# A change to a kernel

A Trainium2 kernel in raw Bass. Each change is traced through the code before it is run; then its result is given, and at the end why.

## The inputs

The reference program's inputs, by name, type and shape:

~~~text
x: float32 [16, 512, 128]
adj: int32 [16, 512, 512]
L0_gnn_W: float32 [128, 128]
L0_gnn_a: float32 [1, 256]
L1_gnn_W: float32 [128, 128]
L1_gnn_a: float32 [256, 1]
L2_gnn_W_w: float32 [128, 128]
L2_gnn_W_b: float32 [128]
L2_gnn_ai_w: float32 [1, 128]
L2_gnn_ai_b: float32 [1]
L2_gnn_aj_w: float32 [1, 128]
L2_gnn_aj_b: float32 [1]
L3_gnn_adj: float32 [1]
L3_gnn_weight: float32 [4, 128, 128]
L3_gnn_bias: float32 [128]
~~~

## The kernel

This version passes the check below. Parts that the changes do not touch are left out, as marked.

~~~python
from contextlib import ExitStack
import concourse.bass as bass
from concourse import mybir
F32 = mybir.dt.float32
BF16 = mybir.dt.bfloat16
I32 = mybir.dt.int32
ALU = mybir.AluOpType
ACT = mybir.ActivationFunctionType
AX = mybir.AxisListType
P = 128
G = 16
N = 512
D = 128
C = N // P
REL = 4
EPS = 1e-5
SLOPE = 0.2
R_MAX = 5.5e34
TINY = 1e-37
LAYERS = 3
UNROLL = 4
S1, S2, DEG = 129, 130, 131
LOOP0, LOOP1 = 1, 13
TILT, FULL, BIAS, Z, RZ = 3, 4, 5, 6, 7
class Item:
    def __init__(self, l, g, r):
        self.l, self.g, self.r, self.b = l, g, r % 4, r % 2
        self.done = g + (G * l + 1)
        self.of_layer = g + 1
def item(n):
    return Item(n // G, n % G, n % G) if n >= 0 else None
def build(nc, x, adj, adj_rows, w0, w0t, a0, w1, w1t, a1, w2, w2t, a2, b2, ab2, w3, b3, out):
    ctx = ExitStack()
    with ctx:
        def sb(name, shape, dt=F32):
            return ctx.enter_context(nc.sbuf_tensor(name, shape, dt))
        def pb(name, shape, dt=F32):
            return ctx.enter_context(nc.psum_tensor(name, shape, dt))
        sems = {}
        def sem(name):
            if name not in sems:
                sems[name] = ctx.enter_context(nc.semaphore(name))
            return sems[name]
        X = sb("X", [P, G, C, D])
        MT = sb("MT", [P, G, C, N], BF16)
# ... lines 46 to 50 left out
        x_cur = sb("x_cur", [P, 2, C, D])
# ... lines 52 to 64 left out
        PT = sb("PT", [P, 2, C, N])
        col_tmp = sb("col_tmp", [P, 2, 8, C])
        residual = sb("residual", [P, 2, C, D])
# ... lines 68 to 70 left out
        y = sb("y", [P, 2, C, D])
        elu_exp = sb("elu_exp", [P, C, D])
        stats = sb("stats", [P, C, 6])
        mean_var = sb("mean_var", [P, 2, C, 2])
        var_eps = sb("var_eps", [P, 2, C])
        rstd = sb("rstd", [P, 2, C])
        split = sb("split", [P, 4, 3, C, D], BF16)
        rest = sb("rest", [P, C, D])
        ident = sb("ident", [P, P])
        ones_bf = sb("ones_bf", [P, 1], BF16)
        col_sum = sb("col_sum", [P, 2, C])
        count = sb("count", [P, 2, C])
        flag_own = sb("flag_own", [P, 2])
# ... lines 84 to 100 left out
        xT_ps = pb("xT_ps", [P, N])
# ... lines 102 to 105 left out
        smax_ps = h_ps[:, 0:2, 132:196]
        block = ctx.enter_context(nc.Block())
        def pipeline(eng, slot, first, layers):
            last = first + G * layers
            n = first - 3
            while n <= last:
                if n >= first and n % G == LOOP0:
                    l = n // G
                    with eng.Fori(LOOP0, LOOP1 - UNROLL + 1, UNROLL) as i:
                        for u in range(UNROLL):
                            slot(lambda k, u=u: Item(l, i + (u + k), LOOP0 + u + k + 4), None)
                    n += LOOP1 - LOOP0
                else:
                    slot(lambda k, n=n: item(n + k) if first <= n + k < last else None, n)
                    n += 1
        def halves(it):
            return it.of_layer + (G if it.l == 2 else 0)
        def landed(it):
            return 16 * (it.g // 4 + 1) if isinstance(it.g, int) else it.g * 4 + (16 - 4 * it.r)
        def settle(eng):
            eng.wait_ge(sem("ready"), 1)
        def not_binary(eng):
            eng.wait_ge(sem("flag"), 1)
            return eng.value_load(flag_int[0:1, 0:1], min_val=0, max_val=1) > 0
        @block.sync
        def _(sp):
            for l, (w, wb, a) in enumerate(((w0t, w0, a0), (w1, w1t, a1), (w2t, w2, a2))):
                sp.dma_start(wx[:, l, 0:D], w).then_inc(sem("w_in"), 16)
                sp.dma_start(w_back[:, l, :], wb).then_inc(sem("w_in"), 16)
                sp.dma_start(a_cols[:, l, :], a).then_inc(sem("w_in"), 16)
            sp.dma_start(bias2_col[:, :], b2.rearrange("(p o) -> p o", o=1)).then_inc(sem("w_in"), 16)
            sp.dma_start(bias2[:, :], b2.partition_broadcast(P)).then_inc(sem("w_in"), 16)
            sp.dma_start(ab2_sb[:, :], ab2.partition_broadcast(P)).then_inc(sem("w_in"), 16)
            def load(it):
                settle(sp)
                if not isinstance(it.g, int) or it.g >= 2:
                    sp.wait_ge(sem("mask"), it.of_layer - 2)
                    sp.wait_ge(sem("flag_sum"), it.of_layer - 2)
                sp.dma_start(adj_in[:, it.b, :, :], adj[it.g, :, :, :]).then_inc(sem(f"adj_in{it.r}"), 16)
            for n in range(4):
                sp.dma_start(X[:, 4 * n:4 * n + 4, :, :], x[4 * n:4 * n + 4, :, :, :].rearrange("g p c d -> p g c d"))\
                    .then_inc(sem(f"x_in{n}"), 16)
                load(item(n))
            sp.dma_start(w_rel[:, :, :], w3.rearrange("r d o -> d r o")).then_inc(sem("w_late"), 16)
            sp.dma_start(bias3[:, :], b3.partition_broadcast(P)).then_inc(sem("w_late"), 16)
            with sp.Fori(4, G - UNROLL + 1, UNROLL) as i:
                for u in range(UNROLL):
                    load(Item(0, i + u, u))
            with sp.If(not_binary(sp)):
                with sp.Fori(0, G) as g:
                    settle(sp)
                    sp.wait_ge(sem("rebuild_taken"), g + 1)
                    sp.dma_start(adj_in[:, 0, :, :], adj[g, :, :, :]).then_inc(sem("rebuild_in"), 16)
                    sp.dma_start(adj_in[:, 1, :, :], adj_rows[g, :, :, :]).then_inc(sem("rebuild_in"), 16)
                with sp.Fori(0, G) as g:
                    settle(sp)
                    sp.wait_ge(sem("rel_adj_free"), g + 1)
                    sp.dma_start(adj_in[:, 0, :, :], adj[g, :, :, :]).then_inc(sem("rel_adj_in"), 16)
                with sp.Fori(0, G) as g:
                    settle(sp)
                    sp.wait_ge(sem("rel_x_new"), g + 2)
                    sp.dma_start(out[g, :, :, :], X[:, g, :, :]).then_inc(sem("rel_out"), 16)
                sp.wait_ge(sem("rel_out"), 16 * G)
            with sp.Else():
                with sp.Fori(0, G) as g:
                    settle(sp)
                    sp.wait_ge(sem("x_new"), g + (G * LAYERS + 1))
                    sp.dma_start(out[g, :, :, :], X[:, g, :, :]).then_inc(sem("out"), 16)
                sp.wait_ge(sem("out"), 16 * G)
        W_IN = 16 * 12
        @block.gpsimd
        def _(pool):
            pool.memset(ident[:], 0.0).then_inc(sem("ident_zero"), 1)
            pool.wait_ge(sem("ident_zero"), 1)
            pool.affine_select(out=ident[:], in_=ident[:], compare_op=ALU.not_equal, fill=1.0, base=0,
                               pattern=[[-1, P]], channel_multiplier=1).then_inc(sem("ident"), 1)
            pool.memset(neg_half[:], -0.5)
            pool.memset(eps_tile[:], EPS)
            pool.memset(minus_one[:], -1.0).then_inc(sem("pool_const"), 1)
            pool.wait_ge(sem("pool_const"), 1)
            def copy_x(it):
                if it.l == 0:
                    for quarter in range(4) if not isinstance(it.g, int) or it.g >= 4 else (0,):
                        pool.wait_ge(sem(f"x_in{quarter}"), 16)
                else:
                    pool.wait_ge(sem("x_new"), it.done - G)
                if not isinstance(it.g, int) or it.l > 0 or it.g >= 2:
                    pool.wait_ge(sem("xT_ps"), it.done - 2)
                pool.tensor_copy(x_cur[:, it.b, :, :], X[:, it.g, :, :]).then_inc(sem("x_cur"), 1)
            def mean_and_residual(it):
                xg = X[:, it.g, :, :]
                settle(pool)
                if not isinstance(it.g, int) or it.l > 0 or it.g >= 2:
                    pool.wait_ge(sem("y_sum"), it.done - 2)
                if it.l in (0, 2):
                    pool.wait_ge(sem("h_mean"), halves(it))
                    if it.l == 0:
                        pool.wait_ge(sem("empty_row"), it.of_layer)
                    pool.tensor_tensor(mean_term[:, it.b, :, :],
                                       h_mean[:, it.b, :].unsqueeze(1).broadcast_to([P, C, D]),
                                       empty_row[:, it.g, :].unsqueeze(2).broadcast_to([P, C, D]),
                                       ALU.mult).then_inc(sem("mean_raw"), 1)
                    settle(pool)
                    pool.wait_ge(sem("mean_raw"), halves(it))
                if it.l == 0:
                    pool.tensor_tensor(residual[:, it.b, :, :], xg, mean_term[:, it.b, :, :],
                                       ALU.add).then_inc(sem("residual"), 1)
                    return
                if it.l == 2:
                    pool.tensor_tensor(mean_term[:, it.b, :, :], mean_term[:, it.b, :, :],
                                       bias2[:, :].unsqueeze(1).broadcast_to([P, C, D]),
                                       ALU.add).then_inc(sem("mean_term"), 1)
                pool.tensor_tensor(residual[:, it.b, :, :], xg, minus_one[:, :].unsqueeze(2).broadcast_to([P, C, D]),
                                   ALU.add).then_inc(sem("residual"), 1)
            def scale_h(it):
                pool.wait_ge(sem("rz_col"), it.of_layer)
                pool.wait_ge(sem("att"), it.done - 2)
                pool.tensor_tensor(h_scaled[:, it.b, :, :], hx[:, it.r, :, 1:1 + D],
                                   col_tmp[:, it.b, RZ, :].unsqueeze(2).broadcast_to([P, C, D]),
                                   ALU.mult).then_inc(sem("h_scaled"), 1)
            def rsqrt(b, mean_var_sem, names, done):
                pool.wait_ge(mean_var_sem, done)
                pool.tensor_tensor(var_eps[:, b, :], mean_var[:, b, :, 1], eps_tile[:], ALU.add)\
                    .then_inc(sem(names[0]), 1)
                pool.wait_ge(sem(names[0]), done)
                pool.tensor_tensor(rstd[:, b, :], var_eps[:, b, :], neg_half[:], ALU.pow)\
                    .then_inc(sem(names[1]), 1)
            def attention_slot(at, n):
                if at(3):
                    copy_x(at(3))
                if at(1) and at(1).l == 1:
                    scale_h(at(1))
                if at(1):
                    mean_and_residual(at(1))
                if at(-1):
                    rsqrt(at(-1).b, sem("mean_var"), ("var_eps", "rstd"), at(-1).done)
            def relation_slot(at, n):
                if at(3):
                    copy_x(at(3))
                if at(1):
                    it = at(1)
                    settle(pool)
                    pool.wait_ge(sem("y_sum"), it.done - 2)
                    pool.tensor_tensor(residual[:, it.b, :, :], X[:, it.g, :, :],
                                       bias3[:, :].unsqueeze(1).broadcast_to([P, C, D]),
                                       ALU.add).then_inc(sem("residual"), 1)
                if at(-1):
                    rsqrt(at(-1).b, sem("mean_var"), ("var_eps", "rstd"), at(-1).done)
            pipeline(pool, attention_slot, 0, LAYERS)
            pool.wait_ge(sem("w_late"), 32)
            with pool.If(not_binary(pool)):
                with pool.Fori(0, G) as g:
                    pool.wait_ge(sem("x_new"), g + (G * 2 + 1))
                    pool.wait_ge(sem("rel_x_new"), g + 1)
                    pool.tensor_copy(x_cur[:, 0, :, :], X[:, g, :, :]).then_inc(sem("rel_x_cur"), 1)
                    pool.tensor_tensor(residual[:, 0, :, :], X[:, g, :, :],
                                       bias3[:, :].unsqueeze(1).broadcast_to([P, C, D]),
                                       ALU.add).then_inc(sem("rel_residual"), 1)
                    rsqrt(0, sem("rel_mean_var"), ("rel_var_eps", "rel_rstd"), g + 1)
            with pool.Else():
                pipeline(pool, relation_slot, G * LAYERS, 1)
        @block.tensor
        def _(pe):
            pe.wait_ge(sem("w_in"), W_IN)
            for l in range(LAYERS):
# ... lines 271 to 276 left out
            def transpose_x(x_sem, done, b):
                pe.wait_ge(x_sem, done)
                for c in range(C):
                    last = pe.transpose(xT_ps[:, c * P:(c + 1) * P], x_cur[:, b, c, :], ident[:])
                return last
            def next_transpose(it):
                if not isinstance(it.g, int) or it.l > 0 or it.g >= 1:
                    pe.wait_ge(sem("xT"), it.done - 1)
                transpose_x(sem("x_cur"), it.done, it.b).then_inc(sem("xT_ps"), 1)
            def project(it):
                pe.wait_ge(sem("xT"), it.done)
                if it.l < LAYERS:
                    if not isinstance(it.g, int) or it.l > 0 or it.g >= 1:
                        pe.wait_ge(sem("hx"), it.done - 1)
                        pe.wait_ge(sem("smax"), it.done - 1)
                elif not isinstance(it.g, int) or it.g >= 1:
                    pe.wait_ge(sem("split_rest"), it.of_layer - 1)
                if it.l == 0:
                    pe.wait_ge(sem("mask"), it.of_layer)
                for c in range(C):
                    lhsT = xT[:, it.b, c * P:(c + 1) * P]
                    if it.l < LAYERS:
                        last = pe.matmul(h_ps[:, c, 0:130], lhsT, wx[:, it.l, :], start=True, stop=True)
                    else:
                        last = pe.matmul(h_ps[:, c, 0:D], lhsT, w_rel[:, 0, :], start=True, stop=True)
                if it.l in (0, 2):
                    for e in range(2):
                        last = pe.matmul(h_mean_ps[:, e, :], x_sum[:, it.b:it.b + 1].broadcast_to([P, P]),
                                         wx[:, it.l, e * 64:(e + 1) * 64], start=True, stop=True)
                if it.l == 0:
                    for ic in range(C):
                        for jc in range(C):
                            last = pe.matmul(h_ps[:, ic, 130:131], MT[:, it.g, jc, ic * P:(ic + 1) * P],
                                             ones_bf[:, 0:1], start=(jc == 0), stop=(jc == C - 1))
                last.then_inc(sem("h_ps"), 1)
# ... lines 312 to 342 left out
            def attention_slot(at, n):
                if at(1):
                    spread_rows(at(1))
                if at(2):
                    project(at(2))
                if n == G - 2:
                    pe.wait_ge(sem("flag_own"), 1)
                    pe.wait_ge(sem("xT"), at(2).done)
                    pe.transpose(xT_ps[:, 0:P], flag_own[:, 0:1].broadcast_to([P, P]), ident[:])\
                        .then_inc(sem("flag_ps"), 1)
                    pe.wait_ge(sem("flag_max"), 1)
                if at(3):
                    next_transpose(at(3))
                if at(0):
                    attend(at(0), (0, 1))
                if at(2):
                    spread_max(at(2))
                if at(0):
                    attend(at(0), (2, 3))
# ... lines 362 to 370 left out
            def relation_slot(at, n):
                if at(2):
                    project(at(2))
                if at(3):
                    next_transpose(at(3))
                if at(0):
                    it = at(0)
                    pe.wait_ge(sem("split"), it.of_layer)
                    pe.wait_ge(sem("y_sum"), it.done - 2)
                    relate(o_ps[it.b], it.g, it.r, True, True).then_inc(sem("att"), 1)
            pipeline(pe, attention_slot, 0, LAYERS)
            pe.wait_ge(sem("w_late"), 32)
            pe.wait_ge(sem("y_sum"), G * LAYERS)
# ... lines 384 to 399 left out
        def _(act):
# ... lines 401 to 406 left out
                act.wait_ge(sem("xT_ps"), it.done)
# ... lines 408 to 411 left out
            def take_h(it):
                act.wait_ge(sem("h_ps"), it.done)
                if it.l == LAYERS:
                    act.copy(split[:, it.r, 0, :, :], h_ps[:, :, 0:D]).then_inc(sem("split_hi"), 1)
                    return
                if it.l in (0, 2):
                    if not isinstance(it.g, int) or it.l > 0 or it.g >= 2:
                        act.wait_ge(sem("mean_raw"), halves(it) - 2)
                    act.activation(h_mean[:, it.b, :].rearrange("p (e d) -> p e d", e=2), h_mean_ps, ACT.Copy,
                                   scale=1.0 / N).then_inc(sem("h_mean"), 1)
                width = 131 if it.l == 0 else 130
                act.copy(hx[:, it.r, :, 1:1 + width], h_ps[:, :, 0:width]).then_inc(sem("hx"), 1)
            def node_factors(it):
                act.wait_ge(sem("shifts"), halves(it))
                for f, (s, scale) in enumerate(((S1, 1 - SLOPE), (S2, 1.0), (S2, SLOPE))):
                    last = act.activation(factors_raw[:, it.b, f, :], hx[:, it.r, :, s], ACT.Exp,
                                          scale=scale, bias=shifts[:, it.b, f:f + 1])
                last.then_inc(sem("factors_raw"), 1)
            def edges(it, cs):
# ... lines 431 to 441 left out
                for c in cs:
                    if it.l == 1:
                        act.wait_ge(sem("edge_lin"), (it.of_layer - 1) * C + (c + 1))
                        act.activation(edge[:, c, :], edge[:, c, :], ACT.Exp, bias=col_tmp[:, it.b, BIAS, c:c + 1],
                                       scale=col_tmp[:, it.b, FULL, c:c + 1]).then_inc(sem("edge"), 1)
                    else:
                        if not isinstance(it.g, int) or it.l > 0 or it.g >= 1:
                            act.wait_ge(sem("PT"), (it.done - 2) * C + (c + 1))
                        act.activation(edge[:, c, :], rows_ps[:], ACT.Relu, bias=neg_d[:, it.b, c:c + 1],
                                       scale=factors[:, it.b, 1, c:c + 1]).then_inc(sem("edge"), 1)
            def elu(it):
                if it.l == 1:
                    act.wait_ge(sem("att"), it.done)
                    src = o_ps[it.b][:, :, 1:1 + D]
                else:
                    act.wait_ge(sem("y_lin"), it.of_layer)
                    src = y[:, it.b, :, :]
                act.wait_ge(sem("y_sum"), it.done - 1)
                act.activation(elu_exp[:, :, :], src, ACT.Exp).then_inc(sem("elu_exp"), 1)
            def flag(it):
                act.wait_ge(sem(f"adj_in{it.r}"), landed(it))
                if not isinstance(it.g, int) or it.g >= 1:
                    act.wait_ge(sem("flag_sum"), it.of_layer - 1)
                act.activation(square_out[:, :], adj_in[:, it.b, :, :].rearrange("p c i -> p (c i)"), ACT.Square,
                               bias=minus_half[:, 0:1], accum_out=flag_sum[:, it.g, :])\
                    .then_inc(sem("flag_sum"), 1)
            def attention_slot(at, n):
                if at(-1) and at(-1).l == 1:
                    elu(at(-1))
                if at(1):
                    edges(at(1), (0, 1))
                if at(2):
                    take_h(at(2))
                if at(-1) and at(-1).l == 2:
                    elu(at(-1))
                if at(1):
                    edges(at(1), (2, 3))
                if at(3):
                    take_xT(at(3))
                if at(3) and at(3).l == 0:
                    flag(at(3))
                if at(2) and at(2).l in (0, 2):
                    node_factors(at(2))
            def relation_slot(at, n):
                if at(2):
                    take_h(at(2))
                if at(3):
                    take_xT(at(3))
                if at(2):
                    it = at(2)
                    act.wait_ge(sem("split_rest"), it.of_layer)
                    act.copy(split[:, it.r, 1, :, :], rest[:, :, :]).then_inc(sem("split_mid"), 1)
            pipeline(act, attention_slot, 0, LAYERS)
            with act.If(not_binary(act)):
                with act.Fori(0, G) as g:
                    act.wait_ge(sem("rel_xT_ps"), g + 1)
                    act.copy(xT[:, 0, :], xT_ps[:]).then_inc(sem("rel_xT"), 1)
                    for r in range(REL):
                        act.wait_ge(sem("rel_h_ps"), g * REL + (r + 1))
                        act.copy(split[:, 0, 0, :, :], h_ps[:, :, 0:D]).then_inc(sem("rel_split_hi"), 1)
                        act.wait_ge(sem("rel_split_rest"), g * REL + (r + 2))
                        act.copy(split[:, 0, 1, :, :], rest[:, :, :]).then_inc(sem("rel_split_mid"), 1)
            with act.Else():
                pipeline(act, relation_slot, G * LAYERS, 1)
        @block.vector
        def _(dve):
            dve.memset(minus_half[:], -0.5)
            dve.memset(ones_bf[:], 1.0).then_inc(sem("ready"), 1)
            dve.memset(shift_add[:], 0.0)
            for f, value in enumerate((1 - SLOPE, -1.0, -SLOPE)):
                dve.memset(shift_k[:, f:f + 1], value)
            dve.memset(hx[:, :, :, 0:1], 1.0).then_inc(sem("ones"), 1)
            dve.wait_ge(sem("wa"), 1)
            dve.tensor_tensor(b2_ab[:, :], b2_a[:, :], ab2_sb[:, :], ALU.add).then_inc(sem("b2_ab"), 1)
            dve.wait_ge(sem("b2_ab"), 1)
            dve.wait_ge(sem("ones"), 1)
            dve.tensor_scalar(shift_add[:, 2, 0:1], b2_ab[:, 0:1], b2_ab[:, 1:2], 1 - SLOPE, ALU.add,
                              ALU.mult).then_inc(sem("shift_add"), 1)
            dve.wait_ge(sem("shift_add"), 1)
            def mask(it):
                dve.wait_ge(sem(f"adj_in{it.r}"), landed(it))
                dve.tensor_scalar(MT[:, it.g, :, :], adj_in[:, it.b, :, :], 0, None, ALU.not_equal)\
                    .then_inc(sem("mask"), 1)
            def own_max(it):
                dve.wait_ge(sem("hx"), it.done)
                if it.l == 0:
                    dve.tensor_scalar(empty_row[:, it.g, :], hx[:, it.r, :, DEG], 0.0, None, ALU.is_equal)\
                        .then_inc(sem("empty_row"), 1)
                s = S1 if it.l == 1 else S2
                dve.tensor_reduce(smax_own[:, it.b:it.b + 1], hx[:, it.r, :, s], AX.X, ALU.max)\
                    .then_inc(sem("smax_own"), 1)
            def node_shifts(it):
                dve.wait_ge(sem("smax_ps"), it.done)
                dve.tensor_reduce(smax[:, it.b:it.b + 1], smax_ps, AX.XY, ALU.max).then_inc(sem("smax"), 1)
                dve.wait_ge(sem("smax"), it.done)
                if it.l in (0, 2):
                    dve.scalar_tensor_tensor(out=shifts[:, it.b, :], in0=shift_k[:, :],
                                             scalar=smax[:, it.b:it.b + 1], in1=shift_add[:, it.l, :],
                                             op0=ALU.mult, op1=ALU.add).then_inc(sem("shifts"), 1)
                    return
                r = hx[:, it.r, :, S2]
                t = col_tmp[:, it.b, :, :]
                dve.tensor_scalar(t[:, 0, :], r, smax[:, it.b:it.b + 1], -1.0, ALU.add, ALU.mult)\
                    .then_inc(sem("neg_z"), 1)
                dve.tensor_scalar(t[:, TILT, :], r, -(1 - SLOPE), None, ALU.mult).then_inc(sem("tilt"), 1)
                dve.wait_ge(sem("neg_z"), it.of_layer)
                dve.scalar_tensor_tensor(out=t[:, 1, :], in0=t[:, 0, :], scalar=SLOPE, in1=t[:, 0, :],
                                         op0=ALU.mult, op1=ALU.min).then_inc(sem("neg_m"), 1)
                dve.wait_ge(sem("neg_m"), it.of_layer)
                dve.tensor_tensor(t[:, 2, :], t[:, 1, :], r, ALU.add).then_inc(sem("r_minus_m"), 1)
            def node_factors(it):
                dve.wait_ge(sem("factors_raw"), halves(it))
                dve.tensor_scalar(factors[:, it.b, :, :], factors_raw[:, it.b, :, :], R_MAX, TINY, ALU.min,
                                  ALU.max).then_inc(sem("factors"), 1)
                dve.wait_ge(sem("factors"), halves(it))
                dve.tensor_scalar(neg_d[:, it.b, :], factors[:, it.b, 2, :], -1.0, None, ALU.mult)\
                    .then_inc(sem("neg_d"), 1)
            def column_terms(it):
                t = col_tmp[:, it.b, :, :]
                dve.tensor_scalar(t[:, FULL, :], empty_col[:, it.g, :], -1.0, 1.0, ALU.mult, ALU.add)\
                    .then_inc(sem("col_full"), 1)
                dve.wait_ge(sem("col_full"), it.of_layer)
                dve.wait_ge(sem("r_minus_m"), it.of_layer)
                dve.tensor_tensor(t[:, BIAS, :], t[:, 2, :], t[:, FULL, :], ALU.mult).then_inc(sem("col_bias"), 1)
                dve.wait_ge(sem("rows_taken"), it.of_layer)
                for c in range(C):
                    dve.scalar_tensor_tensor(out=edge[:, c, :], in0=q_rows[:, 1, :], scalar=t[:, TILT, c:c + 1],
                                             in1=q_rows[:, 0, :], op0=ALU.add, op1=ALU.max)\
                        .then_inc(sem("edge_lin"), 1)
            def weights(it, cs):
                if cs[0] == 0 and (not isinstance(it.g, int) or it.l > 0 or it.g >= 2):
                    dve.wait_ge(sem("att"), it.done - 2)
                for c in cs:
                    dve.wait_ge(sem("edge"), (it.done - 1) * C + (c + 1))
                    m = MT[:, it.g, c, :]
                    if it.l == 1:
                        dve.scalar_tensor_tensor(out=PT[:, it.b, c, :], in0=m, scalar=empty_col[:, it.g, c:c + 1],
                                                 in1=edge[:, c, :], op0=ALU.max, op1=ALU.mult,
                                                 accum_out=col_tmp[:, it.b, Z, c:c + 1]).then_inc(sem("PT"), 1)
                    else:
                        extra = dict(accum_out=col_sum[:, it.b, c:c + 1]) if it.l == 0 else {}
                        dve.scalar_tensor_tensor(out=PT[:, it.b, c, :], in0=edge[:, c, :],
                                                 scalar=factors[:, it.b, 2, c:c + 1], in1=m, op0=ALU.add,
                                                 op1=ALU.mult, **extra).then_inc(sem("PT"), 1)
            def column_sums(it):
                dve.wait_ge(sem("PT"), it.done * C)
                if it.l == 0:
                    dve.tensor_scalar(empty_col[:, it.g, :], col_sum[:, it.b, :], 0.0, None, ALU.is_equal)\
                        .then_inc(sem("empty_col"), 1)
                elif it.l == 1:
                    t = col_tmp[:, it.b, :, :]
                    dve.tensor_scalar(t[:, Z, :], t[:, Z, :], TINY, None, ALU.max).then_inc(sem("z_col"), 1)
                    dve.wait_ge(sem("z_col"), it.of_layer)
                    dve.reciprocal(t[:, RZ, :], t[:, Z, :]).then_inc(sem("rz_col"), 1)
            def take_out(it):
                o = o_ps[it.b]
                dve.wait_ge(sem("att"), it.done)
                if it.l in (0, 2):
                    dve.tensor_scalar(z_row[:, it.b, :], o[:, :, 0], TINY, None, ALU.max).then_inc(sem("z_row"), 1)
                    dve.wait_ge(sem("z_row"), halves(it))
                    dve.reciprocal(rz_row[:, it.b, :], z_row[:, it.b, :]).then_inc(sem("rz_row"), 1)
                    dve.wait_ge(sem("rz_row"), halves(it))
                    if it.l == 0:
                        dve.wait_ge(sem("residual"), it.done)
                    else:
                        dve.wait_ge(sem("mean_term"), it.of_layer)
                    add = residual if it.l == 0 else mean_term
                    for c in range(C):
                        last = dve.scalar_tensor_tensor(out=y[:, it.b, c, :], in0=o[:, c, 1:1 + D],
                                                        scalar=rz_row[:, it.b, c:c + 1], in1=add[:, it.b, c, :],
                                                        op0=ALU.mult, op1=ALU.add)
                    last.then_inc(sem("y_sum" if it.l == 0 else "y_lin"), 1)
                elif it.l == 1:
                    add_elu(it, o[:, :, 1:1 + D])
                else:
                    dve.wait_ge(sem("residual"), it.done)
                    dve.tensor_tensor(y[:, it.b, :, :], o[:, :, 1:1 + D], residual[:, it.b, :, :],
                                      ALU.add).then_inc(sem("y_sum"), 1)
            def add_elu(it, lin):
                dve.wait_ge(sem("elu_exp"), it.done - G)
                dve.wait_ge(sem("residual"), it.done)
                dve.scalar_tensor_tensor(out=elu_exp[:, :, :], in0=elu_exp[:, :, :], scalar=1.0,
                                         in1=residual[:, it.b, :, :], op0=ALU.min,
                                         op1=ALU.add).then_inc(sem("elu_low"), 1)
                dve.wait_ge(sem("elu_low"), it.done - G)
                dve.scalar_tensor_tensor(out=y[:, it.b, :, :], in0=lin, scalar=0.0, in1=elu_exp[:, :, :],
                                         op0=ALU.max, op1=ALU.add).then_inc(sem("y_sum"), 1)
            def moments(b, y_sem, stats_sem, done, name):
                dve.wait_ge(y_sem, done)
                for c in range(C):
                    last = dve.bn_stats(stats[:, c, :], y[:, b, c, :])
                last.then_inc(stats_sem, 1)
                settle(dve)
                dve.wait_ge(stats_sem, done)
                for c in range(C):
                    last = dve.bn_aggr(mean_var[:, b, c, :], stats[:, c, :])
                last.then_inc(sem(name), 1)
            def normalize(b, g, rstd_sem, done, name):
                dve.wait_ge(rstd_sem, done)
                for c in range(C):
                    last = dve.tensor_scalar(X[:, g, c, :], y[:, b, c, :], mean_var[:, b, c, 0:1],
                                             rstd[:, b, c:c + 1], ALU.subtract, ALU.mult)
                last.then_inc(sem(name), 1)
            def rebuild_masks():
                dve.wait_ge(sem("h_ps"), G)
                dve.wait_ge(sem("residual"), G)
                dve.sem_inc(sem("rebuild_taken"), 1)
                with dve.Fori(0, G) as g:
                    dve.wait_ge(sem("rebuild_in"), g * 32 + 32)
                    binary = square_out[:, :].rearrange("p (c i) -> p c i", c=C)
                    for side, empty in enumerate((empty_col, empty_row)):
                        if side:
                            dve.wait_ge(sem("rebuild_count"), g * 2 + 1)
                            dve.wait_ge(sem("rebuild_copied"), g + 1)
                        mark = dve.tensor_scalar(binary, adj_in[:, side, :, :], 0, None, ALU.is_gt)
                        mark.then_inc(sem("rebuild_taken" if side else "rebuild_mask"), 1)
                        if side:
                            dve.wait_ge(sem("rebuild_taken"), g + 2)
                        else:
                            dve.wait_ge(sem("rebuild_mask"), g + 1)
                            dve.tensor_copy(MT[:, g, :, :], binary).then_inc(sem("rebuild_copied"), 1)
                        dve.tensor_reduce(count[:, side, :], binary, AX.X, ALU.add).then_inc(sem("rebuild_count"), 1)
                        dve.wait_ge(sem("rebuild_count"), g * 2 + (side + 1))
                        dve.tensor_scalar(empty[:, g, :], count[:, side, :], 0.0, None, ALU.is_equal)\
                            .then_inc(sem("rebuild_done"), 1)
                dve.wait_ge(sem("rebuild_done"), 2 * G)
            def attention_slot(at, n):
                if n == G - 1:
                    with dve.If(not_binary(dve)):
                        rebuild_masks()
                if at(-1):
                    take_out(at(-1))
                if at(1) and at(1).l == 1:
                    column_terms(at(1))
                if at(3) and at(3).l == 0:
                    mask(at(3))
                if at(1):
                    weights(at(1), (0, 1))
                if at(2):
                    own_max(at(2))
                if at(-1) and at(-1).l == 2:
                    add_elu(at(-1), y[:, at(-1).b, :, :])
                if at(1):
                    weights(at(1), (2, 3))
                    column_sums(at(1))
                if at(2):
                    node_shifts(at(2))
                if at(-1):
                    moments(at(-1).b, sem("y_sum"), sem("stats"), at(-1).done, "mean_var")
                if at(2) and at(2).l in (0, 2):
                    node_factors(at(2))
                if at(-1):
                    normalize(at(-1).b, at(-1).g, sem("rstd"), at(-1).done, "x_new")
                if n == G - 3:
                    dve.wait_ge(sem("flag_sum"), G)
                    dve.tensor_reduce(flag_own[:, 0:1], flag_sum[:, :, 0], AX.X, ALU.max).then_inc(sem("flag_own"), 1)
                    dve.wait_ge(sem("flag_ps"), 1)
                    dve.tensor_reduce(flag_own[:, 1:2], xT_ps[:, 0:P], AX.X, ALU.max).then_inc(sem("flag_max"), 1)
                    dve.wait_ge(sem("flag_max"), 1)
                    dve.tensor_scalar(flag_int[:, :], flag_own[:, 1:2], 0.25 * C * N, None, ALU.is_gt)\
                        .then_inc(sem("flag"), 1)
            def relation_slot(at, n):
                if at(-1):
                    take_out(at(-1))
                if at(2):
                    it = at(2)
                    dve.wait_ge(sem("split_hi"), it.of_layer)
                    if not isinstance(it.g, int) or it.g >= 1:
                        dve.wait_ge(sem("split"), it.of_layer - 1)
                    dve.tensor_tensor(rest[:, :, :], h_ps[:, :, 0:D], split[:, it.r, 0, :, :], ALU.subtract)\
                        .then_inc(sem("split_rest"), 1)
                if at(-1):
                    moments(at(-1).b, sem("y_sum"), sem("stats"), at(-1).done, "mean_var")
                if at(2):
                    dve.wait_ge(sem("split_mid"), it.of_layer)
                    dve.tensor_tensor(split[:, it.r, 2, :, :], rest[:, :, :], split[:, it.r, 1, :, :], ALU.subtract)\
                        .then_inc(sem("split"), 1)
                if at(-1):
                    normalize(at(-1).b, at(-1).g, sem("rstd"), at(-1).done, "x_new")
            pipeline(dve, attention_slot, 0, LAYERS)
            with dve.If(not_binary(dve)):
                dve.sem_inc(sem("rel_adj_free"), 1)
                dve.sem_inc(sem("rel_x_new"), 1)
                dve.sem_inc(sem("rel_split_rest"), 1)
                with dve.Fori(0, G) as g:
                    dve.wait_ge(sem("rel_adj_in"), g * 16 + 16)
                    for r in range(REL):
# ... lines 729 to 742 left out
                        dve.tensor_tensor(y[:, 0, :, :], o_ps[0][:, :, 1:1 + D],
                                          residual[:, 0, :, :] if r == 0 else y[:, 0, :, :], ALU.add)\
                            .then_inc(sem("rel_total" if r == REL - 1 else "rel_sum"), 1)
                    dve.wait_ge(sem("rel_mask"), g * REL + REL)
                    dve.sem_inc(sem("rel_adj_free"), 1)
                    moments(0, sem("rel_total"), sem("rel_stats"), g + 1, "rel_mean_var")
                    normalize(0, g, sem("rel_rstd"), g + 1, "rel_x_new")
            with dve.Else():
                pipeline(dve, relation_slot, G * LAYERS, 1)
def kernel(x, adj, L0_gnn_W, L0_gnn_a, L1_gnn_W, L1_gnn_a, L2_gnn_W_w, L2_gnn_W_b, L2_gnn_ai_w, L2_gnn_ai_b,
           L2_gnn_aj_w, L2_gnn_aj_b, L3_gnn_adj, L3_gnn_weight, L3_gnn_bias):
    import numpy as np
    import concourse.bacc as bacc
# ... lines 756 to 772 left out
    args = [nc.dram_tensor(name, a.shape, mybir.dt.from_np(a.dtype), kind="ExternalInput").ap()
            for name, a in arrays.items()]
    out = nc.dram_tensor("out", (G, P, C, D), F32, kind="ExternalOutput").ap()
# ... lines 776 to 779 left out
~~~

## The check

Each version is built for the chip and then run in the instruction-level simulator with its race detector on. The run must end, and the outputs must be finite and agree with the reference within bounds. A version can fail by a data race, a semaphore race, a deadlock, NaN or inf, wrong values, a read of memory that it has not written, or a refusal by the build. The simulator fills memory that was never written with NaN and refuses most reads of bytes that still belong to an earlier tile. The race detector takes semaphore waits and drains, with what follows from them, as order. Queue order serves between TensorE's matmuls and transposes, except in the row-tile case below; on another engine it does not order a compute instruction's write after an earlier compute instruction's read, whatever the distance. It also counts as data races, when nothing orders them, two engines on one PSUM bank and 32-partition quadrant, reads included; two matmuls from different row tiles of one tiling mode into one bank and quadrant; and two Pool instructions in which different Q7 cores both read or both write the same 16 partitions, the cores being counted from each operand's start partition. A wait on an engine's compute instruction covers its earlier compute instructions. Most reads of SBUF or PSUM bytes last written under another tensor's name are refused, padding included.

## Change 1, to the kernel above

~~~diff
--- before.py
+++ after.py
@@ -20,7 +20,7 @@
 LAYERS = 3
 UNROLL = 4
 S1, S2, DEG = 129, 130, 131
-LOOP0, LOOP1 = 1, 13
+LOOP_END = 13
 TILT, FULL, BIAS, Z, RZ = 3, 4, 5, 6, 7
 class Item:
     def __init__(self, l, g, r):
@@ -74,6 +74,9 @@
         mean_var = sb("mean_var", [P, 2, C, 2])
         var_eps = sb("var_eps", [P, 2, C])
         rstd = sb("rstd", [P, 2, C])
+        neg_mean = sb("neg_mean", [P, 2, C])
+        offset = sb("offset", [P, 2, C])
+        elu_low_arg = sb("elu_low_arg", [P, C, D])
         split = sb("split", [P, 4, 3, C, D], BF16)
         rest = sb("rest", [P, C, D])
         ident = sb("ident", [P, P])
@@ -109,12 +112,13 @@
             last = first + G * layers
             n = first - 3
             while n <= last:
-                if n >= first and n % G == LOOP0:
+                start = 5 if n < G else 1
+                if n >= first and n % G == start:
                     l = n // G
-                    with eng.Fori(LOOP0, LOOP1 - UNROLL + 1, UNROLL) as i:
+                    with eng.Fori(start, LOOP_END - UNROLL + 1, UNROLL) as i:
                         for u in range(UNROLL):
-                            slot(lambda k, u=u: Item(l, i + (u + k), LOOP0 + u + k + 4), None)
-                    n += LOOP1 - LOOP0
+                            slot(lambda k, u=u: Item(l, i + (u + k), start + u + k + 4), None)
+                    n += LOOP_END - start
                 else:
                     slot(lambda k, n=n: item(n + k) if first <= n + k < last else None, n)
                     n += 1
@@ -148,15 +152,40 @@
                 load(item(n))
             sp.dma_start(w_rel[:, :, :], w3.rearrange("r d o -> d r o")).then_inc(sem("w_late"), 16)
             sp.dma_start(bias3[:, :], b3.partition_broadcast(P)).then_inc(sem("w_late"), 16)
+            def copy_x(it):
+                if it.l == 0:
+                    for quarter in range(4) if not isinstance(it.g, int) else (0,):
+                        sp.wait_ge(sem(f"x_in{quarter}"), 16)
+                settle(sp)
+                if it.l > 0:
+                    sp.wait_ge(sem("x_new"), it.done - G)
+                if not isinstance(it.g, int) or it.l > 0 or it.g >= 2:
+                    sp.wait_ge(sem("xT_ps"), it.done - 2)
+                sp.dma_start(x_cur[:, it.b, :, :], X[:, it.g, :, :]).then_inc(sem(f"x_cur{it.r}"), 16)
+            def copy_layer(l):
+                with sp.Fori(0, G - UNROLL + 1, UNROLL) as i:
+                    for u in range(UNROLL):
+                        copy_x(Item(l, i + u, u))
+            for n in range(4):
+                copy_x(item(n))
             with sp.Fori(4, G - UNROLL + 1, UNROLL) as i:
                 for u in range(UNROLL):
                     load(Item(0, i + u, u))
+                    copy_x(Item(0, i + u, u))
+            for n in range(G, G + 3):
+                copy_x(item(n))
             with sp.If(not_binary(sp)):
                 with sp.Fori(0, G) as g:
                     settle(sp)
                     sp.wait_ge(sem("rebuild_taken"), g + 1)
                     sp.dma_start(adj_in[:, 0, :, :], adj[g, :, :, :]).then_inc(sem("rebuild_in"), 16)
                     sp.dma_start(adj_in[:, 1, :, :], adj_rows[g, :, :, :]).then_inc(sem("rebuild_in"), 16)
+            copy_x(item(G + 3))
+            with sp.Fori(4, G - UNROLL + 1, UNROLL) as i:
+                for u in range(UNROLL):
+                    copy_x(Item(1, i + u, u))
+            copy_layer(2)
+            with sp.If(not_binary(sp)):
                 with sp.Fori(0, G) as g:
                     settle(sp)
                     sp.wait_ge(sem("rel_adj_free"), g + 1)
@@ -167,11 +196,7 @@
                     sp.dma_start(out[g, :, :, :], X[:, g, :, :]).then_inc(sem("rel_out"), 16)
                 sp.wait_ge(sem("rel_out"), 16 * G)
             with sp.Else():
-                with sp.Fori(0, G) as g:
-                    settle(sp)
-                    sp.wait_ge(sem("x_new"), g + (G * LAYERS + 1))
-                    sp.dma_start(out[g, :, :, :], X[:, g, :, :]).then_inc(sem("out"), 16)
-                sp.wait_ge(sem("out"), 16 * G)
+                copy_layer(LAYERS)
         W_IN = 16 * 12
         @block.gpsimd
         def _(pool):
@@ -183,15 +208,6 @@
             pool.memset(eps_tile[:], EPS)
             pool.memset(minus_one[:], -1.0).then_inc(sem("pool_const"), 1)
             pool.wait_ge(sem("pool_const"), 1)
-            def copy_x(it):
-                if it.l == 0:
-                    for quarter in range(4) if not isinstance(it.g, int) or it.g >= 4 else (0,):
-                        pool.wait_ge(sem(f"x_in{quarter}"), 16)
-                else:
-                    pool.wait_ge(sem("x_new"), it.done - G)
-                if not isinstance(it.g, int) or it.l > 0 or it.g >= 2:
-                    pool.wait_ge(sem("xT_ps"), it.done - 2)
-                pool.tensor_copy(x_cur[:, it.b, :, :], X[:, it.g, :, :]).then_inc(sem("x_cur"), 1)
             def mean_and_residual(it):
                 xg = X[:, it.g, :, :]
                 settle(pool)
@@ -230,18 +246,25 @@
                 pool.wait_ge(sem(names[0]), done)
                 pool.tensor_tensor(rstd[:, b, :], var_eps[:, b, :], neg_half[:], ALU.pow)\
                     .then_inc(sem(names[1]), 1)
+                pool.wait_ge(sem(names[1]), done)
+                pool.tensor_tensor(offset[:, b, :], neg_mean[:, b, :], rstd[:, b, :], ALU.mult)\
+                    .then_inc(sem(names[2]), 1)
+            def elu_low(it):
+                pool.wait_ge(sem("elu_exp"), it.done - G)
+                pool.wait_ge(sem("residual"), it.done)
+                pool.tensor_tensor(elu_exp[:, :, :], elu_exp[:, :, :], residual[:, it.b, :, :], ALU.add)\
+                    .then_inc(sem("elu_low"), 1)
             def attention_slot(at, n):
-                if at(3):
-                    copy_x(at(3))
+                if at(-1) and at(-1).l in (1, 2):
+                    elu_low(at(-1))
+                if at(1) and at(1).l != 1:
+                    mean_and_residual(at(1))
+                if at(-1):
+                    rsqrt(at(-1).b, sem("mean_var"), ("var_eps", "rstd", "offset"), at(-1).done)
                 if at(1) and at(1).l == 1:
                     scale_h(at(1))
-                if at(1):
                     mean_and_residual(at(1))
-                if at(-1):
-                    rsqrt(at(-1).b, sem("mean_var"), ("var_eps", "rstd"), at(-1).done)
             def relation_slot(at, n):
-                if at(3):
-                    copy_x(at(3))
                 if at(1):
                     it = at(1)
                     settle(pool)
@@ -250,7 +273,7 @@
                                        bias3[:, :].unsqueeze(1).broadcast_to([P, C, D]),
                                        ALU.add).then_inc(sem("residual"), 1)
                 if at(-1):
-                    rsqrt(at(-1).b, sem("mean_var"), ("var_eps", "rstd"), at(-1).done)
+                    rsqrt(at(-1).b, sem("mean_var"), ("var_eps", "rstd", "offset"), at(-1).done)
             pipeline(pool, attention_slot, 0, LAYERS)
             pool.wait_ge(sem("w_late"), 32)
             with pool.If(not_binary(pool)):
@@ -261,7 +284,7 @@
                     pool.tensor_tensor(residual[:, 0, :, :], X[:, g, :, :],
                                        bias3[:, :].unsqueeze(1).broadcast_to([P, C, D]),
                                        ALU.add).then_inc(sem("rel_residual"), 1)
-                    rsqrt(0, sem("rel_mean_var"), ("rel_var_eps", "rel_rstd"), g + 1)
+                    rsqrt(0, sem("rel_mean_var"), ("rel_var_eps", "rel_rstd", "rel_offset"), g + 1)
             with pool.Else():
                 pipeline(pool, relation_slot, G * LAYERS, 1)
         @block.tensor
@@ -282,7 +305,7 @@
             def next_transpose(it):
                 if not isinstance(it.g, int) or it.l > 0 or it.g >= 1:
                     pe.wait_ge(sem("xT"), it.done - 1)
-                transpose_x(sem("x_cur"), it.done, it.b).then_inc(sem("xT_ps"), 1)
+                transpose_x(sem(f"x_cur{it.r}"), landed(it) + 4 * G * it.l, it.b).then_inc(sem("xT_ps"), 1)
             def project(it):
                 pe.wait_ge(sem("xT"), it.done)
                 if it.l < LAYERS:
@@ -456,8 +479,17 @@
                 else:
                     act.wait_ge(sem("y_lin"), it.of_layer)
                     src = y[:, it.b, :, :]
+                act.activation(elu_low_arg[:, :, :], src, ACT.Relu, scale=-1.0).then_inc(sem("elu_low_arg"), 1)
+                act.wait_ge(sem("elu_low_arg"), it.done - G)
                 act.wait_ge(sem("y_sum"), it.done - 1)
-                act.activation(elu_exp[:, :, :], src, ACT.Exp).then_inc(sem("elu_exp"), 1)
+                act.activation(elu_exp[:, :, :], elu_low_arg[:, :, :], ACT.Exp, scale=-1.0)\
+                    .then_inc(sem("elu_exp"), 1)
+            def normalize(b, g, offset_sem, done, name):
+                act.wait_ge(offset_sem, done)
+                for c in range(C):
+                    last = act.activation(X[:, g, c, :], y[:, b, c, :], ACT.Identity, bias=offset[:, b, c:c + 1],
+                                          scale=rstd[:, b, c:c + 1])
+                last.then_inc(sem(name), 1)
             def flag(it):
                 act.wait_ge(sem(f"adj_in{it.r}"), landed(it))
                 if not isinstance(it.g, int) or it.g >= 1:
@@ -482,6 +514,8 @@
                     flag(at(3))
                 if at(2) and at(2).l in (0, 2):
                     node_factors(at(2))
+                if at(-1):
+                    normalize(at(-1).b, at(-1).g, sem("offset"), at(-1).done, "x_new")
             def relation_slot(at, n):
                 if at(2):
                     take_h(at(2))
@@ -491,6 +525,12 @@
                     it = at(2)
                     act.wait_ge(sem("split_rest"), it.of_layer)
                     act.copy(split[:, it.r, 1, :, :], rest[:, :, :]).then_inc(sem("split_mid"), 1)
+                if at(-1):
+                    it = at(-1)
+                    normalize(it.b, it.g, sem("offset"), it.done, "x_new")
+                    settle(act)
+                    act.wait_ge(sem("x_new"), it.done)
+                    act.dma_start(out[it.g, :, :, :], X[:, it.g, :, :]).then_inc(sem("out"), 16)
             pipeline(act, attention_slot, 0, LAYERS)
             with act.If(not_binary(act)):
                 with act.Fori(0, G) as g:
@@ -501,8 +541,10 @@
                         act.copy(split[:, 0, 0, :, :], h_ps[:, :, 0:D]).then_inc(sem("rel_split_hi"), 1)
                         act.wait_ge(sem("rel_split_rest"), g * REL + (r + 2))
                         act.copy(split[:, 0, 1, :, :], rest[:, :, :]).then_inc(sem("rel_split_mid"), 1)
+                    normalize(0, g, sem("rel_offset"), g + 1, "rel_x_new")
             with act.Else():
                 pipeline(act, relation_slot, G * LAYERS, 1)
+                act.wait_ge(sem("out"), 16 * G)
         @block.vector
         def _(dve):
             dve.memset(minus_half[:], -0.5)
@@ -596,6 +638,8 @@
             def take_out(it):
                 o = o_ps[it.b]
                 dve.wait_ge(sem("att"), it.done)
+                if not isinstance(it.g, int) or it.l > 0 or it.g >= 2:
+                    dve.wait_ge(sem("x_new"), it.done - 2)
                 if it.l in (0, 2):
                     dve.tensor_scalar(z_row[:, it.b, :], o[:, :, 0], TINY, None, ALU.max).then_inc(sem("z_row"), 1)
                     dve.wait_ge(sem("z_row"), halves(it))
@@ -618,11 +662,6 @@
                     dve.tensor_tensor(y[:, it.b, :, :], o[:, :, 1:1 + D], residual[:, it.b, :, :],
                                       ALU.add).then_inc(sem("y_sum"), 1)
             def add_elu(it, lin):
-                dve.wait_ge(sem("elu_exp"), it.done - G)
-                dve.wait_ge(sem("residual"), it.done)
-                dve.scalar_tensor_tensor(out=elu_exp[:, :, :], in0=elu_exp[:, :, :], scalar=1.0,
-                                         in1=residual[:, it.b, :, :], op0=ALU.min,
-                                         op1=ALU.add).then_inc(sem("elu_low"), 1)
                 dve.wait_ge(sem("elu_low"), it.done - G)
                 dve.scalar_tensor_tensor(out=y[:, it.b, :, :], in0=lin, scalar=0.0, in1=elu_exp[:, :, :],
                                          op0=ALU.max, op1=ALU.add).then_inc(sem("y_sum"), 1)
@@ -635,13 +674,12 @@
                 dve.wait_ge(stats_sem, done)
                 for c in range(C):
                     last = dve.bn_aggr(mean_var[:, b, c, :], stats[:, c, :])
-                last.then_inc(sem(name), 1)
-            def normalize(b, g, rstd_sem, done, name):
-                dve.wait_ge(rstd_sem, done)
-                for c in range(C):
-                    last = dve.tensor_scalar(X[:, g, c, :], y[:, b, c, :], mean_var[:, b, c, 0:1],
-                                             rstd[:, b, c:c + 1], ALU.subtract, ALU.mult)
-                last.then_inc(sem(name), 1)
+                last.then_inc(sem(name + "_own"), 1)
+                dve.wait_ge(sem(name + "_own"), done)
+                dve.tensor_scalar(neg_mean[:, b, :], mean_var[:, b, :, 0], -1.0, None, ALU.mult)\
+                    .then_inc(sem(name), 1)
+            def finish(it):
+                moments(it.b, sem("y_sum"), sem("stats"), it.done, "mean_var")
             def rebuild_masks():
                 dve.wait_ge(sem("h_ps"), G)
                 dve.wait_ge(sem("residual"), G)
@@ -669,10 +707,12 @@
                 if n == G - 1:
                     with dve.If(not_binary(dve)):
                         rebuild_masks()
+                if at(1) and at(1).l == 1:
+                    column_terms(at(1))
                 if at(-1):
                     take_out(at(-1))
-                if at(1) and at(1).l == 1:
-                    column_terms(at(1))
+                if at(-1) and at(-1).l != 2:
+                    finish(at(-1))
                 if at(3) and at(3).l == 0:
                     mask(at(3))
                 if at(1):
@@ -681,17 +721,14 @@
                     own_max(at(2))
                 if at(-1) and at(-1).l == 2:
                     add_elu(at(-1), y[:, at(-1).b, :, :])
+                    finish(at(-1))
                 if at(1):
                     weights(at(1), (2, 3))
                     column_sums(at(1))
                 if at(2):
                     node_shifts(at(2))
-                if at(-1):
-                    moments(at(-1).b, sem("y_sum"), sem("stats"), at(-1).done, "mean_var")
                 if at(2) and at(2).l in (0, 2):
                     node_factors(at(2))
-                if at(-1):
-                    normalize(at(-1).b, at(-1).g, sem("rstd"), at(-1).done, "x_new")
                 if n == G - 3:
                     dve.wait_ge(sem("flag_sum"), G)
                     dve.tensor_reduce(flag_own[:, 0:1], flag_sum[:, :, 0], AX.X, ALU.max).then_inc(sem("flag_own"), 1)
@@ -711,13 +748,11 @@
                     dve.tensor_tensor(rest[:, :, :], h_ps[:, :, 0:D], split[:, it.r, 0, :, :], ALU.subtract)\
                         .then_inc(sem("split_rest"), 1)
                 if at(-1):
-                    moments(at(-1).b, sem("y_sum"), sem("stats"), at(-1).done, "mean_var")
+                    finish(at(-1))
                 if at(2):
                     dve.wait_ge(sem("split_mid"), it.of_layer)
                     dve.tensor_tensor(split[:, it.r, 2, :, :], rest[:, :, :], split[:, it.r, 1, :, :], ALU.subtract)\
                         .then_inc(sem("split"), 1)
-                if at(-1):
-                    normalize(at(-1).b, at(-1).g, sem("rstd"), at(-1).done, "x_new")
             pipeline(dve, attention_slot, 0, LAYERS)
             with dve.If(not_binary(dve)):
                 dve.sem_inc(sem("rel_adj_free"), 1)
@@ -746,7 +781,6 @@
                     dve.wait_ge(sem("rel_mask"), g * REL + REL)
                     dve.sem_inc(sem("rel_adj_free"), 1)
                     moments(0, sem("rel_total"), sem("rel_stats"), g + 1, "rel_mean_var")
-                    normalize(0, g, sem("rel_rstd"), g + 1, "rel_x_new")
             with dve.Else():
                 pipeline(dve, relation_slot, G * LAYERS, 1)
 def kernel(x, adj, L0_gnn_W, L0_gnn_a, L1_gnn_W, L1_gnn_a, L2_gnn_W_w, L2_gnn_W_b, L2_gnn_ai_w, L2_gnn_ai_b,
~~~

### Trace

1. The hunks, in order.
- `LOOP_END` replaces `LOOP0, LOOP1`; the loop starts at 5 in layer 0 and at 1 later.
- New SBUF tiles: `neg_mean`, `offset`, `elu_low_arg`.
- `copy_x` moves from Pool to SP as a DMA on `x_cur{r}`; the SP `If` is split in two; the binary output leaves SP.
- Pool: `rsqrt` also forms `offset`, a new `elu_low` appears, and the slots are reordered.
- PE waits on `x_cur{r}`.
- ACT: Relu then Exp in `elu`, plus `normalize` and the output DMA.
- DVE: `take_out` waits on `x_new`, `add_elu` is shortened, `moments` adds `neg_mean`, `normalize` goes, and `column_terms` moves ahead of `take_out`.

2. Loop indices. Layer 0 runs `Fori(5, 10, 4)`: i = 5, 9, so slots 5 to 12; slots 13 to 15 stay integers, so the `n == G - 3`, `G - 2` and `G - 1` tests still fire. At i=5, u=0, k=-1 the item is g=4 with r argument 8, so r=0, b=0. The largest item is 12+3=15. Later layers start at 1: i = 1, 5, 9, with residues 1+u+k+4, also correct. In the first looped slot `take_out` handles g=4 and waits x_new >= 3, a real count.

3. Space and operands. `elu_low_arg` is 4*128*4 = 2048 B per partition; the other two are 32 B each. The total cannot be formed because declarations are left out, and the growth is small. All Pool operands are SBUF. ACT's Identity takes [P,1] bias and scale operands, which the Trainium skill's ScalarE page allows.

4. `x_cur{r}` counts. `sp.dma_start(x_cur...)` adds 16. PE waits `landed(it) + 4 * G * it.l`. Item 0: 16. Item 6 in the loop: 6*4+(16-8)=32, the second copy on r=2. Item 15: 64. Item 16: 16+64=80, the fifth on r=0. Item 63: 64+192=256, the sixteenth. Can two in-flight DMAs share a count? The same r recurs four items later, and that copy waits `xT_ps` for the item two before it, after PE has waited the older copy. Full counts are used throughout, as the DMA page demands.

5. Bytes of `x_cur` and X on SP. The overwrite of x_cur[b] waits xT_ps(done-2), hence PE's transposes. Items 0 to 3 read X[0:4] after `x_in0`; looped items wait all quarters. Layer 1 item 0 waits x_new >= 1, and layer 3 item 0 waits 33. These are the right writes.

6. Pool lost its `x_in` and `x_new` waits with `copy_x`. Does `mean_and_residual` still read X safely? In layer 0 it waits `h_mean`, which follows h_ps, xT, xT_ps, x_cur{r} and SP's x_in wait. In later layers it waits y_sum(done-2), which follows `take_out` having waited x_new(done-4); the needed value is x_new(done-16). For item 16, done=17: y_sum >= 15, x_new >= 13, needed 1. The relation layer is alike: y_sum >= 47 implies x_new >= 45, needed 33.

7. ACT writes X[g] in `normalize`. Earlier readers are the x_cur DMA and the residual op. offset(done) follows mean_var, y_sum, and then either DVE's `residual` wait or Pool's in `elu_low`; att follows the projected transpose and so the DMA. Both reads lie behind it.

8. Buffers of the normalisation. y[b] is rewritten in `take_out` after x_new(done-2), which covers ACT's reads. The same wait precedes the rewrites of mean_var[b] and neg_mean[b], and through mean_var those of rstd[b] and offset[b]. `stats` has one buffer: is bn_aggr's read finished before the next bn_stats? `dve.wait_ge(sem(name + "_own"), done)` covers it. `neg_mean` carries the `mean_var` increment that Pool waits on, and y*rstd - mean*rstd is the old value.

9. `elu_low_arg` has one buffer, and the next Relu precedes its y_sum(done-1) wait. Does Relu overwrite bytes that the previous Exp still reads? ACT ended the previous slot in `normalize(at(-1))`, waiting offset(done-1), which implies y_sum, elu_low and elu_exp of that item. Exp is therefore complete. `elu_exp` is rewritten after y_sum(done-1), covering Pool's and DVE's use. Counts run 1 to 32 with `it.done - G`. Algebra: exp(-relu(-x)) = exp(min(x,0)), then + residual (x_g - 1), then + max(lin,0), as before.

10. PSUM sharing in layer 1: ACT's Relu reads o_ps[b]. DVE reads it only after `elu_low`, which follows Exp and so Relu. In layer 2 DVE rewrites y after the same chain, with ACT's read of y complete.

11. `column_terms` moved before `take_out`. It writes `edge`; the previous item's `column_sums` waited PT done*C, so weights' reads are over. FULL and BIAS of item done-2 were read by ACT before `edge`, already awaited. `rows_taken` comes from the unprinted part of `edges`; ACT's elu ahead of it waits only att(at(-1)), its own `elu_low_arg` and the previous y_sum, so the printed lines show no ring.

12. Slot cycles. A layer-2 slot: ACT edges, take_h, elu; Pool elu_low; DVE add_elu and finish; Pool residual(at(1)) with y_sum(at(-1)) and h_mean from the slot before, rsqrt; ACT normalize last. No link leads back. At slot 31, Pool runs elu_low(30), then residual(32) waits y_sum 31, which DVE gives from elu_low. In layer 1, `scale_h` follows rsqrt, so ACT's normalize does not depend on it.

13. The flag. SP copies items 16 to 18 first; item 18 needs xT_ps >= 17, made in PE slot 13, and x_new >= 3. PE slot 14 needs item 16's xT and smax 16, made before DVE's flag wait in slot 13. SP then reads the flag, feeds any rebuild, and copies item 19, first needed at slot 16. The rebuild needs residual 16 from Pool slot 14, which does not need item 19.

14. Relation, binary: ACT does split_mid before normalize, while DVE does finish before waiting split_mid; no cycle. The output DMA waits its own x_new, and only the total 256 is awaited on `out`.

15. Relation, non-binary: `rel_x_new` gets DVE's 1, then ACT's. ACT's first needs rel_offset, which needs Pool past rel_x_new >= 1, so the increments are ordered. y[0] for g+1 waits on matmuls fed by rel_x_cur, whose Pool copy waited rel_x_new g+2; the lines between are partly unprinted. For g=0, DVE's dependence on ACT's later copies covers ACT's reads of y from layer 2.

16. Weighing. No fault survives. The riskiest new accesses are Pool's X read without its own wait, closed by `dve.wait_ge(sem("x_new"), it.done - 2)` through y_sum, and the single `elu_low_arg`, closed by `act.wait_ge(offset_sem, done)`. What remains is the hidden lines and the SBUF total. The forecast is a pass.

Verdict before the run: it passes the check (chance of passing: 80 in 100).

### Result

The version deadlocked.

~~~text
DeadlockException: Deadlock detected!
simulate(): machine quiescent with 33 timeline(s) still parked — deadlock:
  core 0 I-1298: parked on SemWait { wait: SyncWait { sync_type: semaphore, id: 113, ant_name: Some("x_cur0"), wait_mode: sem_ge_imm, wait_value: Some(16), wait_reg: None }, receive_overhead_ns: 29 }
  core 0 I-4446: parked on SemWait { wait: SyncWait { sync_type: semaphore, id: 115, ant_name: Some("xT_ps"), wait_mode: sem_ge_imm, wait_value: Some(1), wait_reg: None }, receive_overhead_ns: 8 }
[cut]
~~~

## Trying a fix

The printed part of the message, which is cut, shows one wait for `x_cur0` at 16 and one for `xT_ps` at 1: PE before item 0's transposes, and ACT, likely in `take_xT`. SP's first loop calls `load(item(n))` for four items before any `copy_x`. `load(item(2))` waits `flag_sum` >= 3 - 2 = 1. ACT reaches `flag(at(3))` only after `take_xT(at(3))`, which waits `xT_ps` 1. PE raises that after `x_cur0` 16, from `copy_x(item(0))`, which SP issues after the loads. The ring closes. Moving the copies to SP in the change's separate `for n in range(4)` set it off. Copies of items 0 and 1 must precede `load(item(2))`; one loop that loads and copies each item supplies this, as the `Fori(4, ...)` loop already does, leaving ACT's order alone.

~~~diff
--- before.py
+++ after.py
@@ -147,8 +147,4 @@
                     sp.wait_ge(sem("flag_sum"), it.of_layer - 2)
                 sp.dma_start(adj_in[:, it.b, :, :], adj[it.g, :, :, :]).then_inc(sem(f"adj_in{it.r}"), 16)
-            for n in range(4):
-                sp.dma_start(X[:, 4 * n:4 * n + 4, :, :], x[4 * n:4 * n + 4, :, :, :].rearrange("g p c d -> p g c d"))\
-                    .then_inc(sem(f"x_in{n}"), 16)
-                load(item(n))
             sp.dma_start(w_rel[:, :, :], w3.rearrange("r d o -> d r o")).then_inc(sem("w_late"), 16)
             sp.dma_start(bias3[:, :], b3.partition_broadcast(P)).then_inc(sem("w_late"), 16)
@@ -168,4 +164,7 @@
                         copy_x(Item(l, i + u, u))
             for n in range(4):
+                sp.dma_start(X[:, 4 * n:4 * n + 4, :, :], x[4 * n:4 * n + 4, :, :, :].rearrange("g p c d -> p g c d"))\
+                    .then_inc(sem(f"x_in{n}"), 16)
+                load(item(n))
                 copy_x(item(n))
             with sp.Fori(4, G - UNROLL + 1, UNROLL) as i:
~~~

`load(item(2))` now follows the copies of items 0 and 1, and `load(item(3))`, needing `flag_sum` 2, also follows item 1's copy. Each later load needs the flag of two items before, whose copy is already issued. The copies wait only `x_in0` and `xT_ps` up to 2, both reachable. Counts and space stay as they were; `w_late` is merely issued earlier. The remaining risk is a race or a second ring in later slots or left-out lines that this early stop hid. Chance of passing: 74 in 100.

The patched version passed the check.

The pass confirms that the start-up ring is gone and that no second fault stops the check; the patched version was not run on a chip. It cures the fault and keeps the copies on SP; the `w_late` loads now go ahead of the X loads, a move no run tested alone. "Copies of items 0 and 1 must precede `load(item(2))`" is too strong: copy 0 must, while copy 1 must precede `load(item(3))`. Nor do the copies wait only `x_in0` and `xT_ps`: `settle(sp)` waits `ready`. That `take_xT` holds ACT's wait rests on a left-out line. SP's own wait is not in the printed part of the message; it is read from `load` in the code.

## Why change 1 failed

The rule comes from the code: one queue issues in order, so a blocked `load` holds back every later `copy_x`. In the kernel before change 1 `copy_x` ran on Pool, so SP's blocked `load(item(2))` did not hold back the copy of item 0.

A chip would hang too (not run). The Trainium skill's DMA page says a DMA's semaphore wait happens on the issuing sequencer before dispatch, and its hang page lists unsatisfiable waits as a cause.

The trace in hindsight. Step 5 is where the ring could first have been seen. Its "Items 0 to 3 read X[0:4] after `x_in0`" is true, but it checks only which data the copies need and never what stands before them on SP. Step 4 likewise took the first `x_cur0` count of 16 as reachable. Its "Item 6 in the loop" is a harmless slip: PE transposes item 6 in slot 3, before the loop, where `landed` gives the same 32.

Steps 12 and 13 looked for rings in later slots, from slot 31 and from items 16 to 19. No step ran slot -3, so step 16's "No fault survives" had no basis for the start-up.

The printed code was enough to raise the doubt: `if not isinstance(it.g, int) or it.g >= 2:` sits in `load`, and the added `for n in range(4):` with `copy_x(item(n))` follows all four loads. Asking what must run before ACT's first `flag` would have led back to that loop.

To carry over. When a copy moves to another engine's queue, run the prologue from its first slot. For each wait ahead of the copy on that queue, check whether its increment depends, through the other engines' slot order, on the copy itself.
